# A change to a kernel

A Trainium2 kernel in raw Bass. Each change is traced through the code before it is run; then its result is given, and at the end why.

## The inputs

From the reference program:

~~~python
kernel_name = 'mk_adaln_ffn_d1_seqx_r8_192d27'
_drawn_inputs = setup_inputs
def setup_inputs(seed: int=0):
    np.random.seed(seed)
    _w = jnp.asarray
    def _rec_inputs():
        import jax
        import jax.numpy as jnp
        _rk = jax.random.key(seed)
        x = -7.109e-05 + 0.9999 * jax.random.normal(jax.random.fold_in(_rk, 1), (32, 32, 256), jnp.float32)
        _lenS = 32 - jax.random.randint(jax.random.fold_in(_rk, 7), (32,), 0, max(1, 32 // 4) + 1, jnp.int32)
        _lenS2 = 32 - jax.random.randint(jax.random.fold_in(_rk, 8), (32,), 0, max(1, 32 // 4) + 1, jnp.int32)
        itok_B_1_198 = jax.random.randint(jax.random.fold_in(_rk, 11), (32,), 1, 199, jnp.int32)
        return (x, itok_B_1_198)
    x, itok_B_1_198 = _rec_inputs()
    def _L0_cond_setup():
        import jax, jax.numpy as jnp
        import numpy as np
        B, C, T = (128, 32, 256)
        S, D = (200, 32)
        key = jax.random.key(seed)
        k1, k2, k3 = jax.random.split(key, 3)
        x = jax.random.normal(k1, (B, C, T), dtype=jnp.float32)
        conditions = jax.random.randint(k2, (B,), 0, S, dtype=jnp.int64)
        weights = jax.random.normal(k3, (S, C, D), dtype=jnp.float32) / jnp.sqrt(jnp.float32(C))
        return {'x': x, 'conditions': conditions, 'weights': weights}
    _L0_cond_all = _L0_cond_setup()
    _L0_cond_in = {k: v for k, v in _L0_cond_all.items() if k in ('weights',)}
    del _L0_cond_all
    def _L0_ffn_setup():
        import jax, jax.numpy as jnp
        import numpy as np
        H = 256
        E = 64
        I = 64
        SI = 64
        TOP_K = 8
        B, T = (2, 64)
        key = jax.random.key(seed)
        ks = jax.random.split(key, 8)
        s = 0.02
        return {'h': jax.random.normal(ks[0], (B, T, H), jnp.float32), 'gate_w': jax.random.normal(ks[1], (E, H), jnp.float32) * s, 'gu_w': jax.random.normal(ks[2], (E, 2 * I, H), jnp.float32) * s, 'dp_w': jax.random.normal(ks[3], (E, H, I), jnp.float32) * s, 'sh_gate_w': jax.random.normal(ks[4], (SI, H), jnp.float32) * s, 'sh_up_w': jax.random.normal(ks[5], (SI, H), jnp.float32) * s, 'sh_down_w': jax.random.normal(ks[6], (H, SI), jnp.float32) * s, 'sh_gate1_w': jax.random.normal(ks[7], (1, H), jnp.float32) * s}
    _L0_ffn_all = _L0_ffn_setup()
    _L0_ffn_in = {k: v for k, v in _L0_ffn_all.items() if k in ('gate_w', 'gu_w', 'dp_w', 'sh_gate_w', 'sh_up_w', 'sh_down_w', 'sh_gate1_w')}
    del _L0_ffn_all
    return {'x': x, 'itok_B_1_198': itok_B_1_198, 'L0_cond_weights': _L0_cond_in['weights'], 'L0_ffn_gate_w': _L0_ffn_in['gate_w'], 'L0_ffn_gu_w': _L0_ffn_in['gu_w'], 'L0_ffn_dp_w': _L0_ffn_in['dp_w'], 'L0_ffn_sh_gate_w': _L0_ffn_in['sh_gate_w'], 'L0_ffn_sh_up_w': _L0_ffn_in['sh_up_w'], 'L0_ffn_sh_down_w': _L0_ffn_in['sh_down_w'], 'L0_ffn_sh_gate1_w': _L0_ffn_in['sh_gate1_w']}
def setup_inputs(seed=0):
    import zlib
    import numpy as np
    out = dict(_drawn_inputs(seed))
    spreads = {}
    factors = {'L0_cond_weights': 8.0,
     'L0_ffn_gate_w': 8.0,
     'L0_ffn_gu_w': 8.0,
     'L0_ffn_dp_w': 8.0,
     'L0_ffn_sh_gate_w': 8.0,
     'L0_ffn_sh_up_w': 8.0,
     'L0_ffn_sh_down_w': 8.0,
     'L0_ffn_sh_gate1_w': 8.0}
    for name, (base, spread) in spreads.items():
        noise = np.random.default_rng([zlib.crc32(name.encode()), seed]).standard_normal(out[name].shape)
        drawn = base * np.exp(spread * noise) if base else spread * noise
        out[name] = jnp.asarray(drawn.astype(out[name].dtype))
    for name, factor in factors.items():
        out[name] = (out[name] * factor).astype(out[name].dtype)
    return out
~~~

## The kernel

This version passes the check below.

~~~python
from contextlib import ExitStack
import concourse.bass as bass
from concourse import mybir
BATCH, CHAN, TIME = 32, 32, 256
STATES, COND = 200, 32
TOKENS = BATCH * COND
HALF = TOKENS // 2
KC = TIME // 128
EXPERTS, INNER, TOP = 64, 64, 8
PAIRS = EXPERTS // 2
LOGITS = EXPERTS + 2
BLOCKS = TOKENS // 128
GROUPS = BATCH * CHAN // 128
SLOTS = 4
WARM_UP = 20
LAG = 3
def adaln_moe_kernel(nc, x, x_t, itok, cond_w, router_w, gu_w, dp_w, sh_gu_w, sh_dp_w, out_t):
    f32, f32r, i32 = mybir.dt.float32, mybir.dt.float32r, mybir.dt.int32
    ALU = mybir.AluOpType
    ACT = mybir.ActivationFunctionType
    AX = mybir.AxisListType
    routing_dram = nc.dram_tensor("routing_dram", (EXPERTS + 1, TOKENS), f32, kind="Internal").ap()
    PIECES = [(0, 0, slice(0, HALF)), (0, 1, slice(0, HALF)), (1, 0, slice(HALF, TOKENS)),
              (1, 1, slice(HALF, HALF + HALF // 2)), (1, 1, slice(HALF + HALF // 2, TOKENS))]
    ctx = ExitStack()
    with ctx:
        def sb(name, shape, dt=f32):
            return ctx.enter_context(nc.sbuf_tensor(name, shape, dt))
        def ps(name, shape, dt=f32):
            return ctx.enter_context(nc.psum_tensor(name, shape, dt))
        def sem(name):
            return ctx.enter_context(nc.semaphore(name))
        x_sb = sb("x_sb", [128, GROUPS, TIME])
        itok_sb = sb("itok_sb", [BATCH, 1], i32)
        table_row = sb("table_row", [BATCH, 1], i32)
        gathered = sb("gathered", [BATCH, CHAN * COND])
        turned = sb("turned", [CHAN, COND, BATCH])
        diag = sb("diag", [128, GROUPS, 128])
        h_hi = sb("h_hi", [128, KC, TOKENS], f32r)
        h_lo = sb("h_lo", [128, KC, TOKENS], f32r)
        rw_raw = sb("rw_raw", [128, KC, LOGITS])
        rw_hi = sb("rw_hi", [128, KC, LOGITS], f32r)
        rw_lo = sb("rw_lo", [128, KC, LOGITS], f32r)
        top8 = sb("top8", [128, BLOCKS, TOP])
        shifted = sb("shifted", [128, BLOCKS, 2, EXPERTS])
        small = sb("small", [128, 2, 4 * TOP + 4])
        denom = sb("denom", [128, 2, 8])
        recip = sb("recip", [128, 2, 8])
        route = sb("route", [128, BLOCKS, EXPERTS + 1])
        logit_t = sb("logit_t", [LOGITS, TOKENS])
        route_t = sb("route_t", [EXPERTS + 1, TOKENS])
        ident = sb("ident", [128, 128])
        gu_raw = sb("gu_raw", [128, 2, KC * 256])
        gu_hi = sb("gu_hi", [128, 2, KC * 256], f32r)
        gu_lo = sb("gu_lo", [128, 2, KC * 256], f32r)
        dp_raw = sb("dp_raw", [128, 2, TIME])
        dp_hi = sb("dp_hi", [128, 2, TIME], f32r)
        dp_lo = sb("dp_lo", [128, 2, TIME], f32r)
        route_bc = sb("route_bc", [128, 2, TOKENS])
        silu_sb = sb("silu_sb", [128, 2, HALF])
        inter = sb("inter", [128, SLOTS, HALF])
        inter_hi = sb("inter_hi", [128, SLOTS, HALF], f32r)
        inter_lo = sb("inter_lo", [128, SLOTS, HALF], f32r)
        sh_gu_raw = sb("sh_gu_raw", [128, KC * 128])
        sh_gu_hi = sb("sh_gu_hi", [128, KC * 128], f32r)
        sh_gu_lo = sb("sh_gu_lo", [128, KC * 128], f32r)
        sh_dp_raw = sb("sh_dp_raw", [128, TIME])
        sh_dp_hi = sb("sh_dp_hi", [128, TIME], f32r)
        sh_dp_lo = sb("sh_dp_lo", [128, TIME], f32r)
        sh_route_bc = sb("sh_route_bc", [INNER, TOKENS])
        sh_silu = sb("sh_silu", [INNER, 2, HALF])
        sh_inter = sb("sh_inter", [INNER, 2, HALF])
        sh_inter_parts = sb("sh_inter_parts", [128, 2, HALF], f32r)
        xt_sb = sb("xt_sb", [128, KC, TOKENS])
        out_sb = sb("out_sb", [128, KC, TOKENS])
        acc = ps("acc", [128, KC * 2, HALF])
        gate_ps = ps("gate_ps", [128, 2, HALF])
        up_ps = ps("up_ps", [128, 2, HALF])
        itok_in = sem("itok_in")
        x_in = sem("x_in")
        rw_in = sem("rw_in")
        xt_in = sem("xt_in")
        gu_in = [sem(f"gu_in{s}") for s in range(2)]
        dp_in = [sem(f"dp_in{s}") for s in range(2)]
        route_in = [sem(f"route_in{s}") for s in range(2)]
        route_first_in = [[sem(f"route_first_in{s}{h}") for h in range(2)] for s in range(2)]
        table_row_ready = sem("table_row_ready")
        gather_in = sem("gather_in")
        turned_ready = sem("turned_ready")
        diag_zero = sem("diag_zero")
        diag_ready = sem("diag_ready")
        ident_step = sem("ident_step")
        h_ps_ready = sem("h_ps_ready")
        h_hi_ready = sem("h_hi_ready")
        h_ready = sem("h_ready")
        rw_hi_ready = sem("rw_hi_ready")
        rw_ready = sem("rw_ready")
        logit_t_ps_ready = sem("logit_t_ps_ready")
        logit_t_ready = sem("logit_t_ready")
        logits_ready = sem("logits_ready")
        router_step = sem("router_step")
        shifted_ready = sem("shifted_ready")
        exp_ready = sem("exp_ready")
        route_ready = sem("route_ready")
        route_t_ps_ready = sem("route_t_ps_ready")
        route_t_ready = sem("route_t_ready")
        route_out = sem("route_out")
        gu_hi_ready = sem("gu_hi_ready")
        gu_ready = sem("gu_ready")
        dp_hi_ready = sem("dp_hi_ready")
        dp_ready = sem("dp_ready")
        gate_done = sem("gate_done")
        up_done = sem("up_done")
        silu_done = sem("silu_done")
        gated = sem("gated")
        weighted = sem("weighted")
        inter_hi_ready = sem("inter_hi_ready")
        inter_ready = sem("inter_ready")
        down_done = sem("down_done")
        sh_gu_in = sem("sh_gu_in")
        sh_dp_in = sem("sh_dp_in")
        sh_route_in = sem("sh_route_in")
        sh_gu_hi_ready = sem("sh_gu_hi_ready")
        sh_gu_ready = sem("sh_gu_ready")
        sh_dp_hi_ready = sem("sh_dp_hi_ready")
        sh_dp_ready = sem("sh_dp_ready")
        sh_gate_up_done = sem("sh_gate_up_done")
        sh_silu_done = sem("sh_silu_done")
        sh_gated = sem("sh_gated")
        sh_weighted = sem("sh_weighted")
        sh_inter_hi_ready = sem("sh_inter_hi_ready")
        sh_inter_ready = sem("sh_inter_ready")
        acc_done = sem("acc_done")
        out_ready = sem("out_ready")
        stored = sem("stored")
        block = ctx.enter_context(nc.Block())
        @block.sync
        def _(sp):
            sp.dma_start(itok_sb[:, :], itok).then_inc(itok_in, 16)
            sp.dma_start(x_sb[:, :, :], x.rearrange("(g p) t -> p g t", p=128)).then_inc(x_in, 16)
            sp.dma_start(rw_raw[:, :, :], router_w.rearrange("(k p) e -> p k e", p=128)).then_inc(rw_in, 16)
            def load_gu(p, s):
                sp.dma_start(gu_raw[:, s, :], gu_w[bass.ds(p, 1), :, :].rearrange("a p n -> (a p) n")
                             ).then_inc(gu_in[s], 16)
            def load_dp(p, s):
                sp.dma_start(dp_raw[:, s, :], dp_w[bass.ds(p, 1), :, :].rearrange("a p n -> (a p) n")
                             ).then_inc(dp_in[s], 16)
            sp.wait_ge(gather_in, 16)
            load_gu(0, 0)
            load_gu(1, 1)
            sp.dma_start(sh_gu_raw[:, :], sh_gu_w).then_inc(sh_gu_in, 16)
            load_dp(0, 0)
            load_dp(1, 1)
            sp.dma_start(sh_dp_raw[:, :], sh_dp_w).then_inc(sh_dp_in, 16)
            sp.wait_ge(gu_ready, 1)
            load_gu(2, 0)
            sp.wait_ge(gu_ready, 2)
            load_gu(3, 1)
            sp.wait_ge(dp_ready, 1)
            load_dp(2, 0)
            def store_route(half):
                n = slice(half * HALF, (half + 1) * HALF)
                sp.wait_ge(route_t_ready, half + 1)
                sp.dma_start(routing_dram[:, n], route_t[:, n]).then_inc(route_out, 16)
            def load_route(p, s, n, arrived):
                rows = routing_dram[bass.ds(p * 2, 2), n].rearrange("e (o n) -> e o n", o=1)
                sp.dma_start(route_bc[:, s, n], rows.to_broadcast([2, INNER, n.stop - n.start])
                             ).then_inc(arrived, 16)
            halves = [slice(0, HALF), slice(HALF, TOKENS)]
            store_route(0)
            sp.wait_ge(route_out, 16)
            load_route(0, 0, halves[0], route_first_in[0][0])
            store_route(1)
            load_route(1, 1, halves[0], route_first_in[1][0])
            sp.wait_ge(route_out, 32)
            load_route(0, 0, halves[1], route_first_in[0][1])
            load_route(1, 1, halves[1], route_first_in[1][1])
            sp.dma_start(sh_route_bc[:, :], routing_dram[EXPERTS:EXPERTS + 1, :].to_broadcast([INNER, TOKENS])
                         ).then_inc(sh_route_in, 16)
            def refill_route(i, s):
                sp.wait_ge(weighted, i * 4 + (2 * s + 2))
                load_route(i * 2 + (s + 2), s, slice(0, TOKENS), route_in[s])
            def refill_gu(i, s):
                sp.wait_ge(gu_ready, i * 2 + (s + 3))
                load_gu(i * 2 + (s + 4), s)
            def refill_dp(i, s):
                sp.wait_ge(dp_ready, i * 2 + (s + 2))
                load_dp(i * 2 + (s + 3), 1 - s)
            refill_route(0, 0)
            refill_gu(0, 0)
            refill_dp(0, 0)
            sp.dma_start(xt_sb[:, :, :], x_t.rearrange("(k p) n -> p k n", p=128)).then_inc(xt_in, 16)
            refill_route(0, 1)
            refill_gu(0, 1)
            refill_dp(0, 1)
            last = PAIRS // 2 - 2
            with sp.Fori(1, last) as i:
                for s in range(2):
                    refill_route(i, s)
                    refill_gu(i, s)
                    refill_dp(i, s)
            refill_route(last, 0)
            refill_dp(last, 0)
            refill_route(last, 1)
            for n, (half, k, cols) in enumerate(PIECES):
                sp.wait_ge(out_ready, n + 1)
                sp.dma_start(out_t[k * 128:k * 128 + 128, cols], out_sb[:, k, cols]).then_inc(stored, 16)
            sp.wait_ge(stored, 16 * len(PIECES))
        @block.gpsimd
        def _(pool):
            pool.memset(ident[:, :], 0.0).then_inc(ident_step, 1)
            pool.wait_ge(ident_step, 1)
            pool.affine_select(out=ident[:, :], in_=ident[:, :], compare_op=ALU.not_equal, fill=1.0,
                               base=0, pattern=[[-1, 128]], channel_multiplier=1).then_inc(ident_step, 1)
            pool.wait_ge(table_row_ready, 1)
            pool.indirect_dma_start(
                out=gathered[:, :], out_offset=None, in_=cond_w,
                in_offset=bass.IndirectOffsetOnAxis(ap=table_row[:, 0:1], axis=0),
                bounds_check=STATES - 1, oob_is_err=False).then_inc(gather_in, 16)
            def weight(i, j, first):
                s, half = j // 2, j % 2
                pool.wait_ge(gated, i * 4 + (j + 1))
                if first:
                    pool.wait_ge(route_first_in[s][half], 16)
                elif half == 0:
                    pool.wait_ge(route_in[s], i * 16)
                pool.tensor_tensor(inter[:, j, :], inter[:, j, :],
                                   route_bc[:, s, half * HALF:(half + 1) * HALF], ALU.mult
                                   ).then_inc(weighted, 1)
            for j in range(SLOTS):
                weight(0, j, True)
            pool.wait_ge(sh_route_in, 16)
            for half in range(2):
                pool.wait_ge(sh_gated, half + 1)
                pool.tensor_tensor(sh_inter[:, half, :], sh_inter[:, half, :],
                                   sh_route_bc[:, half * HALF:(half + 1) * HALF], ALU.mult
                                   ).then_inc(sh_weighted, 1)
            with pool.Fori(1, PAIRS // 2) as i:
                for j in range(SLOTS):
                    weight(i, j, False)
        @block.scalar
        def _(act):
            act.wait_ge(rw_in, 16)
            act.activation(rw_hi[:, :, :], rw_raw[:, :, :], ACT.Copy).then_inc(rw_hi_ready, 1)
            def split_gu(i, s, first):
                act.wait_ge(gu_in[s], i * 16 + 16)
                if not first:
                    act.wait_ge(up_done, i * 4 + (2 * s - 2))
                act.activation(gu_hi[:, s, :], gu_raw[:, s, :], ACT.Copy).then_inc(gu_hi_ready, 1)
            def split_dp(i, s, first):
                act.wait_ge(dp_in[s], i * 16 + 16)
                if not first:
                    act.wait_ge(down_done, i * 4 + (2 * s - 2))
                act.activation(dp_hi[:, s, :], dp_raw[:, s, :], ACT.Copy).then_inc(dp_hi_ready, 1)
            def silu(i, j, first):
                act.wait_ge(gate_done, i * 4 + (j + 1))
                if not (first and j < 2):
                    act.wait_ge(gated, i * 4 + (j - 1))
                act.activation(silu_sb[:, j % 2, :], gate_ps[:, j % 2, :], ACT.Silu).then_inc(silu_done, 1)
            def inter_split(i, j, first):
                act.wait_ge(weighted, i * 4 + (j + 1))
                if not first:
                    act.wait_ge(down_done, i * 4 + (j - 3))
                act.activation(inter_hi[:, j % SLOTS, :], inter[:, j % SLOTS, :], ACT.Copy
                               ).then_inc(inter_hi_ready, 1)
            def h_split(half):
                for k in range(KC):
                    act.wait_ge(h_ps_ready, 2 * half + k + 1)
                    act.activation(h_hi[:, k, half * HALF:(half + 1) * HALF], acc[:, 2 * k + half, :], ACT.Copy
                                   ).then_inc(h_hi_ready, 1)
            def logit_t_copy(half):
                act.wait_ge(logit_t_ps_ready, half + 1)
                act.activation(logit_t[:, half * HALF:(half + 1) * HALF], acc[0:LOGITS, half, :], ACT.Copy
                               ).then_inc(logit_t_ready, 1)
            def route_t_copy(half):
                act.wait_ge(route_t_ps_ready, half + 1)
                act.activation(route_t[:, half * HALF:(half + 1) * HALF], acc[0:EXPERTS + 1, half, :], ACT.Copy
                               ).then_inc(route_t_ready, 1)
            def router_exp(half):
                act.wait_ge(shifted_ready, half + 1)
                act.activation(small[:, half, :], small[:, half, :], ACT.Exp).then_inc(exp_ready, 1)
                act.activation(shifted[:, 4 * half:4 * half + 4, :, :], shifted[:, 4 * half:4 * half + 4, :, :],
                               ACT.Exp).then_inc(exp_ready, 1)
            def shared_split_gu():
                act.wait_ge(sh_gu_in, 16)
                act.activation(sh_gu_hi[:, :], sh_gu_raw[:, :], ACT.Copy).then_inc(sh_gu_hi_ready, 1)
            def shared_split_dp():
                act.wait_ge(sh_dp_in, 16)
                act.activation(sh_dp_hi[:, :], sh_dp_raw[:, :], ACT.Copy).then_inc(sh_dp_hi_ready, 1)
            def shared_silu(half):
                act.wait_ge(sh_gate_up_done, half + 1)
                act.activation(sh_silu[:, half, :], gate_ps[0:INNER, half, :], ACT.Silu).then_inc(sh_silu_done, 1)
            def shared_inter_split(half):
                act.wait_ge(sh_weighted, half + 1)
                act.activation(sh_inter_parts[0:INNER, half, :], sh_inter[:, half, :], ACT.Copy
                               ).then_inc(sh_inter_hi_ready, 1)
            h_split(0)
            split_gu(0, 0, True)
            h_split(1)
            split_gu(0, 1, True)
            logit_t_copy(0)
            shared_split_gu()
            logit_t_copy(1)
            split_dp(0, 0, True)
            split_dp(0, 1, True)
            router_exp(0)
            silu(0, 0, True)
            silu(0, 1, True)
            route_t_copy(0)
            split_gu(1, 0, False)
            silu(0, 2, True)
            router_exp(1)
            silu(0, 3, True)
            route_t_copy(1)
            shared_silu(0)
            shared_silu(1)
            shared_split_dp()
            def slot(i, j, first=False, end=False):
                silu(i, j, False)
                if j == 0:
                    split_gu(i, 1, False)
                if j == 2 and not end:
                    split_gu(i + 1, 0, False)
                if j >= LAG:
                    inter_split(i, j - LAG, False)
                else:
                    inter_split(i - 1, j - LAG + SLOTS, first)
                if j % 2 == 1:
                    split_dp(i, j // 2, False)
            inter_split(0, 0, True)
            for j in range(SLOTS):
                slot(1, j, first=True)
            for half in range(2):
                shared_inter_split(half)
            with act.Fori(2, PAIRS // 2 - 1) as i:
                for j in range(SLOTS):
                    slot(i, j)
            for j in range(SLOTS):
                slot(PAIRS // 2 - 1, j, end=True)
            for j in range(SLOTS - LAG, SLOTS):
                inter_split(PAIRS // 2 - 1, j, False)
        @block.vector
        def _(dve):
            dve.memset(diag[:, :, :], 0.0).then_inc(diag_zero, 1)
            dve.wait_ge(itok_in, 16)
            dve.tensor_scalar(table_row[:, :], itok_sb[:, :], 0.0, float(STATES - 1), ALU.max, ALU.min
                              ).then_inc(table_row_ready, 1)
            dve.wait_ge(gather_in, 16)
            dve.transpose(turned[:, :, :], gathered[:, :].rearrange("b (c d) -> b d c", d=COND)
                          ).then_inc(turned_ready, 1)
            dve.wait_ge(diag_zero, 1)
            dve.wait_ge(turned_ready, 1)
            by_place = turned[:, :, :].rearrange("c d (g j) -> c j g d", j=4)
            for half in range(2):
                g = slice(4 * half, 4 * half + 4)
                for j in range(4):
                    dve.tensor_copy(diag[32 * j:32 * j + 32, g, 32 * j:32 * j + 32], by_place[:, j, g, :]
                                    ).then_inc(diag_ready, 1)
            dve.wait_ge(rw_hi_ready, 1)
            dve.tensor_tensor(rw_lo[:, :, :], rw_raw[:, :, :], rw_hi[:, :, :].bitcast(f32), ALU.subtract
                              ).then_inc(rw_ready, 1)
            def h_split(half):
                hs = slice(half * HALF, (half + 1) * HALF)
                for k in range(KC):
                    dve.wait_ge(h_hi_ready, 2 * half + k + 1)
                    dve.tensor_tensor(h_lo[:, k, hs], acc[:, 2 * k + half, :], h_hi[:, k, hs].bitcast(f32),
                                      ALU.subtract).then_inc(h_ready, 1)
            def split_gu(i, s):
                dve.wait_ge(gu_hi_ready, i * 2 + (s + 1))
                dve.tensor_tensor(gu_lo[:, s, :], gu_raw[:, s, :], gu_hi[:, s, :].bitcast(f32), ALU.subtract
                                  ).then_inc(gu_ready, 1)
            def split_dp(i, s):
                dve.wait_ge(dp_hi_ready, i * 2 + (s + 1))
                dve.tensor_tensor(dp_lo[:, s, :], dp_raw[:, s, :], dp_hi[:, s, :].bitcast(f32), ALU.subtract
                                  ).then_inc(dp_ready, 1)
            def gate(i, j, first):
                dve.wait_ge(silu_done, i * 4 + (j + 1))
                dve.wait_ge(up_done, i * 4 + (j + 1))
                if not first:
                    dve.wait_ge(inter_ready, i * 4 + (j - 3))
                dve.tensor_tensor(inter[:, j, :], silu_sb[:, j % 2, :], up_ps[:, j % 2, :], ALU.mult
                                  ).then_inc(gated, 1)
            def inter_split(i, j):
                dve.wait_ge(inter_hi_ready, i * 4 + (j + 1))
                dve.tensor_tensor(inter_lo[:, j, :], inter[:, j, :], inter_hi[:, j, :].bitcast(f32), ALU.subtract
                                  ).then_inc(inter_ready, 1)
            steps = [0]
            def step(ins):
                steps[0] += 1
                ins.then_inc(router_step, 1)
            def router_shift(half):
                b4 = slice(4 * half, 4 * half + 4)
                logits = acc[:, 2 + half, 0:4 * LOGITS].rearrange("p (b e) -> p b e", b=4)
                dve.wait_ge(logits_ready, half + 1)
                for b in range(4):
                    step(dve.max(top8[:, 4 * half + b, :], logits[:, b, 0:EXPERTS]))
                step(dve.tensor_scalar(small[:, half, 4 * TOP:4 * TOP + 4], logits[:, :, EXPERTS], -1.0, None,
                                       ALU.mult))
                dve.wait_ge(router_step, steps[0] - 1)
                for b in range(4):
                    step(dve.match_replace(shifted[:, 4 * half + b, 1, :], top8[:, 4 * half + b, :],
                                           logits[:, b, 0:EXPERTS], -3.0e38))
                step(dve.tensor_tensor(small[:, half, 0:4 * TOP].rearrange("p (b e) -> p b e", b=4),
                                       top8[:, b4, :], top8[:, b4, 0:1].to_broadcast([128, 4, TOP]), ALU.subtract))
                step(dve.tensor_tensor(shifted[:, b4, 0, :], logits[:, :, 0:EXPERTS],
                                       top8[:, b4, 0:1].to_broadcast([128, 4, EXPERTS]), ALU.subtract))
                dve.wait_ge(router_step, steps[0])
                dve.tensor_tensor(shifted[:, b4, 1, :], shifted[:, b4, 1, :],
                                  top8[:, b4, 0:1].to_broadcast([128, 4, EXPERTS]), ALU.subtract
                                  ).then_inc(shifted_ready, 1)
            def router_normalise(half):
                b4 = slice(4 * half, 4 * half + 4)
                dve.wait_ge(exp_ready, 2 * half + 1)
                step(dve.tensor_reduce(denom[:, half, 0:4],
                                       small[:, half, 0:4 * TOP].rearrange("p (b e) -> p b e", b=4), AX.X, ALU.add))
                step(dve.tensor_scalar(denom[:, half, 4:8], small[:, half, 4 * TOP:4 * TOP + 4], 1.0, None, ALU.add))
                dve.wait_ge(router_step, steps[0])
                step(dve.reciprocal(recip[:, half, :], denom[:, half, :]))
                dve.wait_ge(exp_ready, 2 * half + 2)
                step(dve.tensor_tensor(route[:, b4, 0:EXPERTS], shifted[:, b4, 0, :], shifted[:, b4, 1, :],
                                       ALU.subtract))
                dve.wait_ge(router_step, steps[0])
                dve.tensor_copy(route[:, b4, EXPERTS], recip[:, half, 4:8]).then_inc(route_ready, 1)
                dve.tensor_tensor(route[:, b4, 0:EXPERTS], route[:, b4, 0:EXPERTS],
                                  recip[:, half, 0:4].rearrange("p (b e) -> p b e", e=1)
                                  .to_broadcast([128, 4, EXPERTS]), ALU.mult).then_inc(route_ready, 1)
            def shared_split_gu():
                dve.wait_ge(sh_gu_hi_ready, 1)
                dve.tensor_tensor(sh_gu_lo[:, :], sh_gu_raw[:, :], sh_gu_hi[:, :].bitcast(f32), ALU.subtract
                                  ).then_inc(sh_gu_ready, 1)
            def shared_split_dp():
                dve.wait_ge(sh_dp_hi_ready, 1)
                dve.tensor_tensor(sh_dp_lo[:, :], sh_dp_raw[:, :], sh_dp_hi[:, :].bitcast(f32), ALU.subtract
                                  ).then_inc(sh_dp_ready, 1)
            def shared_gate(half):
                dve.wait_ge(sh_silu_done, half + 1)
                dve.tensor_tensor(sh_inter[:, half, :], sh_silu[:, half, :], gate_ps[INNER:128, half, :], ALU.mult
                                  ).then_inc(sh_gated, 1)
            def shared_inter_split(half):
                dve.wait_ge(sh_inter_hi_ready, half + 1)
                dve.tensor_tensor(sh_inter_parts[INNER:128, half, :], sh_inter[:, half, :],
                                  sh_inter_parts[0:INNER, half, :].bitcast(f32), ALU.subtract
                                  ).then_inc(sh_inter_ready, 1)
            h_split(0)
            split_gu(0, 0)
            h_split(1)
            split_gu(0, 1)
            shared_split_gu()
            router_shift(0)
            split_dp(0, 0)
            split_dp(0, 1)
            router_normalise(0)
            gate(0, 0, True)
            gate(0, 1, True)
            router_shift(1)
            gate(0, 2, True)
            split_gu(1, 0)
            router_normalise(1)
            gate(0, 3, True)
            shared_gate(0)
            shared_gate(1)
            shared_split_dp()
            def slot(i, j, end=False):
                gate(i, j, False)
                if j == 0:
                    split_gu(i, 1)
                if j == 2 and not end:
                    split_gu(i + 1, 0)
                if j >= LAG:
                    inter_split(i, j - LAG)
                else:
                    inter_split(i - 1, j - LAG + SLOTS)
                if j % 2 == 1:
                    split_dp(i, j // 2)
            inter_split(0, 0)
            for j in range(SLOTS):
                slot(1, j)
            for half in range(2):
                shared_inter_split(half)
            with dve.Fori(2, PAIRS // 2 - 1) as i:
                for j in range(SLOTS):
                    slot(i, j)
            for j in range(SLOTS):
                slot(PAIRS // 2 - 1, j, end=True)
            for j in range(SLOTS - LAG, SLOTS):
                inter_split(PAIRS // 2 - 1, j)
            dve.wait_ge(xt_in, 16)
            for half, k, cols in PIECES:
                dve.wait_ge(acc_done, 2 * half + k + 1)
                dve.tensor_tensor(out_sb[:, k, cols], acc[:, 2 * k + half, cols.start - half * HALF:cols.stop - half * HALF],
                                  xt_sb[:, k, cols], ALU.add).then_inc(out_ready, 1)
        @block.tensor
        def _(pe):
            def passes(out, w_hi, w_lo, m_hi, m_lo, start, stop):
                pe.matmul(out, w_hi, m_hi, start=start, stop=False)
                pe.matmul(out, w_hi, m_lo, start=False, stop=False)
                return pe.matmul(out, w_lo, m_hi, start=False, stop=stop)
            def condition(half):
                pe.wait_ge(diag_ready, 4 * half + 4)
                for k in range(KC):
                    for g in range(GROUPS // 2):
                        gg = half * (GROUPS // 2) + g
                        mm = pe.matmul(acc[:, 2 * k + half, g * 128:g * 128 + 128],
                                       x_sb[:, gg, k * 128:k * 128 + 128], diag[:, gg, :], start=True, stop=True)
                    mm.then_inc(h_ps_ready, 1)
            def logits(half):
                for k in range(KC):
                    pe.wait_ge(h_ready, 2 * half + k + 1)
                    n = slice(half * HALF, (half + 1) * HALF)
                    mm = passes(acc[0:LOGITS, half, :], rw_hi[:, k, :], rw_lo[:, k, :], h_hi[:, k, n], h_lo[:, k, n],
                                k == 0, k == KC - 1)
                mm.then_inc(logit_t_ps_ready, 1)
            def logits_transpose(half):
                pe.wait_ge(logit_t_ready, half + 1)
                for b in range(4):
                    n = slice((4 * half + b) * 128, (4 * half + b + 1) * 128)
                    mm = pe.transpose(acc[:, 2 + half, b * LOGITS:(b + 1) * LOGITS], logit_t[:, n],
                                      ident[0:LOGITS, 0:LOGITS])
                mm.then_inc(logits_ready, 1)
            def route_transpose(half):
                pe.wait_ge(route_ready, 2 * half + 2)
                for b in range(4):
                    mm = pe.transpose(acc[0:EXPERTS + 1, half, b * 128:b * 128 + 128],
                                      route[:, 4 * half + b, :], ident[:, :])
                mm.then_inc(route_t_ps_ready, 1)
            def product(i, j, part, bank, done):
                s, half = j // 2, j % 2
                for k in range(KC):
                    w = slice(k * 256 + part * 128, k * 256 + part * 128 + 128)
                    n = slice(half * HALF, (half + 1) * HALF)
                    mm = passes(bank[:, half, :], gu_hi[:, s, w], gu_lo[:, s, w], h_hi[:, k, n], h_lo[:, k, n],
                                k == 0, k == KC - 1)
                mm.then_inc(done, 1)
            def gate_up(i, j, first):
                if j % 2 == 0:
                    pe.wait_ge(gu_ready, i * 2 + (j // 2 + 1))
                if not (first and j < 2):
                    pe.wait_ge(gated, i * 4 + (j - 1))
                product(i, j, 0, gate_ps, gate_done)
                product(i, j, 1, up_ps, up_done)
            def shared_gate_up(half):
                pe.wait_ge(gated, half + 3)
                n = slice(half * HALF, (half + 1) * HALF)
                for k in range(KC):
                    w = slice(k * 128, k * 128 + 128)
                    mm = passes(gate_ps[:, half, :], sh_gu_hi[:, w], sh_gu_lo[:, w], h_hi[:, k, n], h_lo[:, k, n],
                                k == 0, k == KC - 1)
                mm.then_inc(sh_gate_up_done, 1)
            def shared_down(half):
                pe.wait_ge(sh_inter_ready, half + 1)
                for k in range(KC):
                    w, out = slice(k * 128, k * 128 + 128), acc[:, 2 * k + half, :]
                    pe.matmul(out, sh_dp_hi[:, w], sh_inter_parts[:, half, :], start=False, stop=False)
                    pe.matmul(out, sh_dp_lo[0:INNER, w], sh_inter_parts[0:INNER, half, :], start=False, stop=False)
            def down(i, j, first, last=False):
                s, half = j // 2, j % 2
                if half == 0:
                    pe.wait_ge(dp_ready, i * 2 + (s + 1))
                pe.wait_ge(inter_ready, i * 4 + (j + 1))
                for k in range(KC):
                    w = slice(k * 128, k * 128 + 128)
                    mm = passes(acc[:, 2 * k + half, :], dp_hi[:, s, w], dp_lo[:, s, w],
                                inter_hi[:, j, :], inter_lo[:, j, :], first and s == 0, last)
                    if last:
                        mm.then_inc(acc_done, 1)
                if not last:
                    mm.then_inc(down_done, 1)
            pe.wait_ge(ident_step, 2)
            with pe.Fori(0, WARM_UP // 4) as _:
                for _ in range(4):
                    pe.matmul(gate_ps[:, 0, 0:128], ident[:, :], ident[:, :], start=True, stop=True)
            pe.wait_ge(x_in, 16)
            condition(0)
            condition(1)
            pe.wait_ge(rw_ready, 1)
            logits(0)
            logits(1)
            logits_transpose(0)
            pe.wait_ge(gu_ready, 1)
            product(0, 0, 0, gate_ps, gate_done)
            logits_transpose(1)
            product(0, 0, 1, up_ps, up_done)
            gate_up(0, 1, True)
            route_transpose(0)
            gate_up(0, 2, True)
            gate_up(0, 3, True)
            pe.wait_ge(sh_gu_ready, 1)
            route_transpose(1)
            shared_gate_up(0)
            shared_gate_up(1)
            for j in range(SLOTS):
                if j < 2:
                    pe.wait_ge(sh_gated, j + 1)
                gate_up(1, j, False)
                down(0, j, True)
            with pe.Fori(2, PAIRS // 2) as i:
                for j in range(SLOTS):
                    gate_up(i, j, False)
                    down(i - 1, j, False)
            pe.wait_ge(sh_dp_ready, 1)
            for half in range(2):
                shared_down(half)
            for half in range(2):
                down(PAIRS // 2 - 1, half, False)
                down(PAIRS // 2 - 1, 2 + half, False, last=True)
def kernel(x, itok_B_1_198, L0_cond_weights, L0_ffn_gate_w, L0_ffn_gu_w, L0_ffn_dp_w, L0_ffn_sh_gate_w,
           L0_ffn_sh_up_w, L0_ffn_sh_down_w, L0_ffn_sh_gate1_w):
    import numpy as np
    import concourse.bacc as bacc
    from concourse.bass_utils import run_bass_kernel_spmd
    x, gu, dp = np.asarray(x), np.asarray(L0_ffn_gu_w), np.asarray(L0_ffn_dp_w)
    sh_gate, sh_up, sh_down = map(np.asarray, (L0_ffn_sh_gate_w, L0_ffn_sh_up_w, L0_ffn_sh_down_w))
    f32 = gu.dtype
    gu_all = gu.reshape(PAIRS, 2, 2, INNER, KC, 128).transpose(0, 5, 4, 2, 1, 3).reshape(
        PAIRS, 128, KC * 256)
    sh_gu = np.stack([w.reshape(INNER, KC, 128).transpose(2, 1, 0) for w in (sh_gate, sh_up)], axis=2)
    dp_all = dp.reshape(PAIRS, 2, TIME, INNER).transpose(0, 1, 3, 2).reshape(PAIRS, 128, TIME)
    router = np.zeros((TIME, LOGITS), f32)
    router[:, :EXPERTS] = np.asarray(L0_ffn_gate_w).T
    router[:, EXPERTS] = np.asarray(L0_ffn_sh_gate1_w)[0]
    arrays = {
        "x": np.ascontiguousarray(x.reshape(BATCH * CHAN, TIME)),
        "x_t": np.ascontiguousarray(x.reshape(TOKENS, TIME).T),
        "itok": np.ascontiguousarray(itok_B_1_198).reshape(BATCH, 1),
        "cond_w": np.ascontiguousarray(np.asarray(L0_cond_weights).reshape(STATES, CHAN * COND)),
        "router_w": router,
        "gu_w": np.ascontiguousarray(gu_all),
        "dp_w": np.ascontiguousarray(dp_all),
        "sh_gu_w": np.ascontiguousarray(sh_gu).reshape(128, KC * 128),
        "sh_dp_w": np.concatenate([sh_down.T, sh_down.T]),
    }
    nc = bacc.Bacc("TRN2", target_bir_lowering=False, num_devices=1)
    args = [nc.dram_tensor(f"in_{n}", a.shape, mybir.dt.from_np(a.dtype), kind="ExternalInput").ap()
            for n, a in arrays.items()]
    out = nc.dram_tensor("out_t", (TIME, TOKENS), mybir.dt.from_np(x.dtype), kind="ExternalOutput").ap()
    adaln_moe_kernel(nc, *args, out)
    r = run_bass_kernel_spmd(nc, [{f"in_{n}": a for n, a in arrays.items()}], core_ids=[0])
    return np.ascontiguousarray(r.results[0]["out_t"].T).reshape(x.shape)
~~~

## The check

Each version is built for the chip and then run in the instruction-level simulator with its race detector on. The run must end, and the outputs must be finite and agree with the reference within bounds. A version can fail by a data race, a semaphore race, a deadlock, NaN or inf, wrong values, a read of memory that it has not written, or a refusal by the build. The simulator fills memory that was never written with NaN and refuses most reads of bytes that still belong to an earlier tile.

## Change 1, to the kernel above

~~~diff
--- before.py
+++ after.py
@@ -13,6 +13,7 @@
 GROUPS = BATCH * CHAN // 128
 SLOTS = 4
 WARM_UP = 20
+UNITS = 2 * PAIRS
 LAG = 3
 def adaln_moe_kernel(nc, x, x_t, itok, cond_w, router_w, gu_w, dp_w, sh_gu_w, sh_dp_w, out_t):
     f32, f32r, i32 = mybir.dt.float32, mybir.dt.float32r, mybir.dt.int32
@@ -77,7 +78,7 @@
         gate_ps = ps("gate_ps", [128, 2, HALF])
         up_ps = ps("up_ps", [128, 2, HALF])
         itok_in = sem("itok_in")
-        x_in = sem("x_in")
+        x_in = [sem(f"x_in{h}") for h in range(2)]
         rw_in = sem("rw_in")
         xt_in = sem("xt_in")
         gu_in = [sem(f"gu_in{s}") for s in range(2)]
@@ -137,15 +138,21 @@
         @block.sync
         def _(sp):
             sp.dma_start(itok_sb[:, :], itok).then_inc(itok_in, 16)
-            sp.dma_start(x_sb[:, :, :], x.rearrange("(g p) t -> p g t", p=128)).then_inc(x_in, 16)
             sp.dma_start(rw_raw[:, :, :], router_w.rearrange("(k p) e -> p k e", p=128)).then_inc(rw_in, 16)
+            def load_x(half):
+                g = GROUPS // 2
+                sp.dma_start(x_sb[:, half * g:half * g + g, :],
+                             x[half * HALF:half * HALF + HALF, :].rearrange("(g p) t -> p g t", p=128)
+                             ).then_inc(x_in[half], 16)
             def load_gu(p, s):
                 sp.dma_start(gu_raw[:, s, :], gu_w[bass.ds(p, 1), :, :].rearrange("a p n -> (a p) n")
                              ).then_inc(gu_in[s], 16)
             def load_dp(p, s):
                 sp.dma_start(dp_raw[:, s, :], dp_w[bass.ds(p, 1), :, :].rearrange("a p n -> (a p) n")
                              ).then_inc(dp_in[s], 16)
+            load_x(0)
             sp.wait_ge(gather_in, 16)
+            load_x(1)
             load_gu(0, 0)
             load_gu(1, 1)
             sp.dma_start(sh_gu_raw[:, :], sh_gu_w).then_inc(sh_gu_in, 16)
@@ -454,8 +461,8 @@
             gate(0, 1, True)
             router_shift(1)
             gate(0, 2, True)
+            router_normalise(1)
             split_gu(1, 0)
-            router_normalise(1)
             gate(0, 3, True)
             shared_gate(0)
             shared_gate(1)
@@ -496,6 +503,7 @@
                 pe.matmul(out, w_hi, m_lo, start=False, stop=False)
                 return pe.matmul(out, w_lo, m_hi, start=False, stop=stop)
             def condition(half):
+                pe.wait_ge(x_in[half], 16)
                 pe.wait_ge(diag_ready, 4 * half + 4)
                 for k in range(KC):
                     for g in range(GROUPS // 2):
@@ -552,7 +560,7 @@
                     w, out = slice(k * 128, k * 128 + 128), acc[:, 2 * k + half, :]
                     pe.matmul(out, sh_dp_hi[:, w], sh_inter_parts[:, half, :], start=False, stop=False)
                     pe.matmul(out, sh_dp_lo[0:INNER, w], sh_inter_parts[0:INNER, half, :], start=False, stop=False)
-            def down(i, j, first, last=False):
+            def down(i, j, first):
                 s, half = j // 2, j % 2
                 if half == 0:
                     pe.wait_ge(dp_ready, i * 2 + (s + 1))
@@ -560,16 +568,23 @@
                 for k in range(KC):
                     w = slice(k * 128, k * 128 + 128)
                     mm = passes(acc[:, 2 * k + half, :], dp_hi[:, s, w], dp_lo[:, s, w],
-                                inter_hi[:, j, :], inter_lo[:, j, :], first and s == 0, last)
-                    if last:
-                        mm.then_inc(acc_done, 1)
-                if not last:
-                    mm.then_inc(down_done, 1)
+                                inter_hi[:, j, :], inter_lo[:, j, :], first and s == 0, False)
+                mm.then_inc(down_done, 1)
+            def last_down(half):
+                for k in range(KC):
+                    w = slice(k * 128, k * 128 + 128)
+                    pe.wait_ge(dp_ready, PAIRS - 1)
+                    pe.wait_ge(inter_ready, UNITS - 3 + half)
+                    passes(acc[:, 2 * k + half, :], dp_hi[:, 0, w], dp_lo[:, 0, w],
+                           inter_hi[:, half, :], inter_lo[:, half, :], False, False)
+                    pe.wait_ge(dp_ready, PAIRS)
+                    pe.wait_ge(inter_ready, UNITS - 1 + half)
+                    passes(acc[:, 2 * k + half, :], dp_hi[:, 1, w], dp_lo[:, 1, w],
+                           inter_hi[:, 2 + half, :], inter_lo[:, 2 + half, :], False, True).then_inc(acc_done, 1)
             pe.wait_ge(ident_step, 2)
             with pe.Fori(0, WARM_UP // 4) as _:
                 for _ in range(4):
                     pe.matmul(gate_ps[:, 0, 0:128], ident[:, :], ident[:, :], start=True, stop=True)
-            pe.wait_ge(x_in, 16)
             condition(0)
             condition(1)
             pe.wait_ge(rw_ready, 1)
@@ -601,8 +616,7 @@
             for half in range(2):
                 shared_down(half)
             for half in range(2):
-                down(PAIRS // 2 - 1, half, False)
-                down(PAIRS // 2 - 1, 2 + half, False, last=True)
+                last_down(half)
 def kernel(x, itok_B_1_198, L0_cond_weights, L0_ffn_gate_w, L0_ffn_gu_w, L0_ffn_dp_w, L0_ffn_sh_gate_w,
            L0_ffn_sh_up_w, L0_ffn_sh_down_w, L0_ffn_sh_gate1_w):
     import numpy as np
~~~

### Trace

1. The diff, hunk by hunk.
- `UNITS = 2 * PAIRS` = 64.
- `x_in` becomes two semaphores.
- SP: the whole `x_sb` load is removed; `load_x(half)` loads groups 4·half..4·half+3 on `x_in[half]`; `load_x(0)` stands before `sp.wait_ge(gather_in, 16)`, `load_x(1)` after it.
- DVE: `router_normalise(1)` moves ahead of `split_gu(1, 0)`; touches `exp_ready`, `route_ready`, `gu_ready`, `gu_lo[:, 0]`.
- PE: `condition(half)` waits on `x_in[half]`.
- `down` loses `last`; new `last_down(half)` reads `dp_hi/dp_lo`, `inter_hi/inter_lo`, writes `acc`, increments `acc_done`.
- PE: `pe.wait_ge(x_in, 16)` is removed.
- The tail calls `last_down(half)` in place of two `down` calls.

2. The x loads. `x` has 1024 rows, `GROUPS` = 8, g = 4, `HALF` = 512. Half 0 takes rows 0..511 as `(g p) t -> p g t`, shape [128, 4, 256], into `x_sb[:, 0:4, :]`; half 1 takes rows 512..1023 into `x_sb[:, 4:8, :]`. Row 512 + 128·g' + p lands in group 4+g', the same element as in the whole load. `condition(half)` reads `x_sb[:, gg, ...]` with gg = 4·half + g, so 0..3 or 4..7. Each read is behind `pe.wait_ge(x_in[half], 16)`, and each semaphore has one DMA, so only its full 16 meets the wait. The removed wait is replaced for both halves. PE is the only reader of `x_sb`.

3. Can `load_x(1)` behind `gather_in` close a cycle? The gather needs `table_row_ready`, which DVE raises after `itok_in`; the `itok` load is SP's first instruction. Nothing in that chain needs PE or `x_in[1]`. The chain ends.

4. The DVE swap, deadlock question. DVE order is now `router_shift(1)`, `gate(0,2)`, `router_normalise(1)`, `split_gu(1,0)`, `gate(0,3)`. `router_normalise(1)` waits `exp_ready` ≥ 3 and ≥ 4, raised by ACT's `router_exp(1)`. ACT's stream before it: `route_t_copy(0)`, `split_gu(1, 0, False)`, `silu(0,2)`.
- `route_t_copy(0)` needs `route_transpose(0)`, which needs `route_ready` ≥ 2 from `router_normalise(0)`, earlier on DVE.
- ACT `split_gu(1,0)` waits `gu_in[0]` ≥ 32 (`load_gu(2, 0)` after `gu_ready` ≥ 1) and `up_done` ≥ 4 − 2 = 2, from `gate_up(0, 1)`. Neither needs `gu_ready` = 3.
- `silu(0,2)` waits `gate_done` ≥ 3 and `gated` ≥ 1; `gate_up(0,2)` waits `gu_ready` ≥ 0 + 1 + 1 = 2 and `gated` ≥ 1.
- `router_exp(1)` waits `shifted_ready` ≥ 2, from `router_shift(1)`, earlier on DVE.
None of these depends on DVE's `split_gu(1,0)`.

5. Who waits on `gu_ready` ≥ 3? PE's `gate_up(1, 0)` (2 + 1 = 3), which follows `route_transpose(1)` and both `shared_gate_up`; and SP's `refill_gu(0, 0)` (0 + 3), which follows `store_route(1)`. Both come after work that needs `router_normalise(1)` anyway. DVE's `split_gu(1,0)` waits `gu_hi_ready` ≥ 3, raised by ACT before `router_exp(1)`, so it is met by then. `gu_ready` increments keep their order (0,0), (0,1), (1,0).

6. Data order of the swap. `split_gu(1,0)` writes `gu_lo[:, 0]`, last read by `product(0,1,1)`; its wait `gu_hi_ready` ≥ 3 follows ACT's `up_done` ≥ 2, which closes the overwrite. New neighbours: `router_normalise(1)` now follows `gate(0,2)` (writes `inter[:, 2]`); it touches `small`, `denom`, `recip`, `shifted`, `route`, none shared. `split_gu(1,0)` follows the multiply on `route`, again disjoint, and precedes `gate(0,3)`, which writes `inter[:, 3]`. The `step` calls occur in the same sequence, `router_shift(1)` then `router_normalise(1)`, so `steps[0]` values are unchanged.

7. `last_down` counts. The last trip is i = `PAIRS // 2 - 1` = 15. The removed calls waited:
- `down(15, 0)`: `dp_ready` ≥ 31, `inter_ready` ≥ 61, slot s = 0, `inter[:, 0]`.
- `down(15, 2)`: `dp_ready` ≥ 32, `inter_ready` ≥ 63, s = 1, `inter[:, 2]`.
- `down(15, 1)`: `inter_ready` ≥ 62, s = 0, j = 1.
- `down(15, 3)`: `inter_ready` ≥ 64, s = 1, j = 3.
New, half 0: `PAIRS - 1` = 31 and `UNITS - 3` = 61 before `dp[:, 0]`, `inter_hi[:, 0]`; then 32 and `UNITS - 1` = 63 before `dp[:, 1]`, `inter_hi[:, 2]`. Half 1: 31 and 62 for j = 1; 32 and 64 for j = 3. Totals on DVE: `split_dp` runs twice for i = 0 and twice per trip i = 1..15, 32 in all; `inter_split` runs 1 + 15·4 + 3 = 64 times. All waits are reachable. The n-th `inter_ready` is unit n − 1, so 61 is (15,0) and 64 is (15,3). `inter_hi` is covered since DVE's `inter_split` waits `inter_hi_ready` first; likewise `dp_hi` through `dp_hi_ready`.

8. The removed `down_done` increments. `down(15,0)` and `down(15,1)` raised it to 61 and 62; now it ends at 15·4 = 60. Does any wait need more? Only ACT waits on it. `split_dp(15, 1)`: 60 + (2 − 2) = 60. `split_dp(15, 0)`: 58. `inter_split(15, j)`: 60 + (j − 3), largest j = 3 gives 60. A middle trip, i = 8: `inter_split(8, 0)` needs 29, raised inside the unchanged loop. The highest demand is 60, raised by `down(14, 3)` in the last loop trip (i = 15), which needs `inter_ready` ≥ 60 from `slot(15, 2)` and `dp_ready` ≥ 30 already met at `down(14, 2)`. `slot(15,2)` on ACT needs `inter_split(14,3)`: `down_done` ≥ 56 and `gate_up(15,2)`, both earlier on PE than `down(14,3)`. No wait is left unmet.

9. `acc_done` and banks. `acc` is [128, 4, 512] fp32, one 2 KiB bank per index 2k + half. Increments now come as half 0 k 0 (1, bank 0), half 0 k 1 (2, bank 2), half 1 k 0 (3, bank 1), half 1 k 1 (4, bank 3). DVE waits `2 * half + k + 1` and reads `acc[:, 2 * k + half]`: 1 → bank 0, 2 → bank 2, 3 → bank 1, 4 → bank 3 for both last pieces. Can PE still write a bank DVE reads? After increment 1, PE writes banks 2, 1, 3 only; after 2, banks 1 and 3; after 3, bank 3. The increment sits on the last matmul of each bank, and the Trainium skill, "TensorE: Matmul & The Clock Gate", states that matmuls start and end in program order. `shared_down` writes precede `last_down`.

10. Accumulation. Each bank still receives pair 30 (s = 0, j = half) and pair 31 (s = 1, j = 2 + half), with `w` slicing the same k; `start=False` throughout, `stop=True` on the final matmul only. The group was opened by `down(0, j, True)` with `first and s == 0`, unchanged; in `down` the old `last` was False for all remaining calls. Only the interleaving across banks differs, and written-bits are per bank. Operand shapes and dtypes equal those of `down`.

11. Weighing. The x halves map to the right groups with their own semaphores, the DVE swap forms no cycle, the tail waits equal the removed ones, and `down_done` = 60 meets every waiter. One extra semaphore is small against the 256 on the core, of which some are reserved. The riskiest new access is DVE's read of bank 0 while `last_down` continues in banks 2, 1, 3; it is closed by `.then_inc(acc_done, 1)` on that bank's last matmul with `dve.wait_ge(acc_done, 2 * half + k + 1)`. The version is expected to pass.

Verdict before the run: it passes the check (chance of passing: 93 in 100).

### Result

The version passed the check.

## Why change 1 passed

A near version failed with a data race:

~~~text
PsumBankConflict: PSUM bank conflict (core 0): DVE READ(acc) and the earlier PE WRITE(acc) both use PSUM bank 3, partitions 0-31, and nothing orders them: the earlier instruction is PE instruction #1239 and engine DVE is only synchronized with PE instructions through #1236.
Prior Instruction I-1122 :  PE Matmult out=[dt.float32@acc_set+1792:[[2048, 128], [1, 256]]] in=[dt.float32r@inter_hi_set+1792:[[2048, 128], [1, 256]], dt.float32r@dp_lo_set+384:[[512, 128], [1, 128]]] start_tensor_calc=False stop_tensor_calc=True tile_size=(128, 128) tile_position=(0, 0)  update:S[acc_done]++1
[cut]
~~~

From that version to this one:

~~~diff
--- before.py
+++ after.py
@@ -493,6 +493,6 @@
                 inter_split(PAIRS // 2 - 1, j)
             dve.wait_ge(xt_in, 16)
-            for n, (half, k, cols) in enumerate(PIECES):
-                dve.wait_ge(acc_done, n + 1)
+            for half, k, cols in PIECES:
+                dve.wait_ge(acc_done, 2 * half + k + 1)
                 dve.tensor_tensor(out_sb[:, k, cols], acc[:, 2 * k + half, cols.start - half * HALF:cols.stop - half * HALF],
                                   xt_sb[:, k, cols], ALU.add).then_inc(out_ready, 1)
@@ -574,5 +574,4 @@
                 for k in range(KC):
                     w = slice(k * 128, k * 128 + 128)
-                    pieces = 2 if (half, k) == (1, KC - 1) else 1
                     pe.wait_ge(dp_ready, PAIRS - 1)
                     pe.wait_ge(inter_ready, UNITS - 3 + half)
@@ -581,9 +580,6 @@
                     pe.wait_ge(dp_ready, PAIRS)
                     pe.wait_ge(inter_ready, UNITS - 1 + half)
-                    for c in range(pieces):
-                        n = slice(c * HALF // pieces, (c + 1) * HALF // pieces)
-                        passes(acc[:, 2 * k + half, n], dp_hi[:, 1, w], dp_lo[:, 1, w],
-                               inter_hi[:, 2 + half, n], inter_lo[:, 2 + half, n], False, c == pieces - 1
-                               ).then_inc(acc_done, 1)
+                    passes(acc[:, 2 * k + half, :], dp_hi[:, 1, w], dp_lo[:, 1, w],
+                           inter_hi[:, 2 + half, :], inter_lo[:, 2 + half, :], False, True).then_inc(acc_done, 1)
             pe.wait_ge(ident_step, 2)
             with pe.Fori(0, WARM_UP // 4) as _:
~~~

The tightest place is bank 3. `PIECES` reads it as two pieces of 256 columns, and `last_down(1)` writes it last. The rule comes from the Trainium skill, "PSUM — Partial Sum Buffer": two engines in one bank and quadrant collide even on disjoint columns. The message applies the same rule.

Here `passes(acc[:, 2 * k + half, :], dp_hi[:, 1, w], ...).then_inc(acc_done, 1)` gives one increment per bank, on that bank's last matmul. `dve.wait_ge(acc_done, 2 * half + k + 1)` yields 1, 2, 3, 4, 4, so both reads of bank 3 follow every PE write to it.

The near version set `pieces = 2` for bank 3, incremented after each piece and waited `acc_done` ≥ `n + 1`. The fourth increment came after columns 0..255, while three matmuls on columns 256..511 were still unordered against DVE. The message matches this. `acc_set+1792` is 3·512 + 256, with 256 columns. `dp_lo_set+384` is slot 1, k = 1. #1237 to #1239 are the three matmuls of one `passes` call, and #1236 is the last matmul of the call before it. The DVE instruction is cut from the message; it is likely the fourth piece's read, the only one that waits for 4.

The dropped `down_done` increments are harmless, since the count ends at 60 and no wait exceeds 60. On the chip: not run.

The trace in hindsight. Step 9 decided it: one increment per bank, on the last matmul, and "4 → bank 3 for both last pieces". Steps 7 and 8 recount correctly (31/61, 32/63, 31/62, 32/64; `down_done` ends at 60).

Step 10 is false in "written-bits are per bank". On trn2 there is one bit per 32-partition quadrant and fp32 column, and only the clearing is per bank and quadrant. The conclusion stands, because no matmul in `last_down` has `start=True`.

Step 11 named bank 0 as the riskiest read. The near run points to bank 3, which the same two lines close. The pass confirms in the simulator that the DVE swap and the split x load form no cycle. No step rested on left-out lines.

To carry over. When the last matmuls into PSUM are regrouped, check that what a reader waits for covers the last matmul into that bank and quadrant, as an increment on it or on a later matmul does. A reader of finished columns still conflicts with another engine's unordered write to other columns of the same bank and quadrant.
